# A change to a kernel

A Trainium2 kernel in raw Bass. Each change is traced through the code before it is run; then its result is given, and at the end why.

## The inputs

From the reference program:

~~~python
kernel_name = 'mk_adaln_d1_jaxref_r4_1663d6'
~~~

The reference program's inputs, by name, type and shape:

~~~text
L0_attn_hidden_states: float32 [2, 2048, 512]
L0_attn_in_proj_w: float32 [2048, 512]
L0_attn_conv_w: float32 [1024, 1, 4]
L0_attn_conv_b: float32 [1024]
L0_attn_x_proj_w: float32 [160, 1024]
L0_attn_dt_proj_w: float32 [1024, 128]
L0_attn_dt_proj_b: float32 [1024]
L0_attn_A_log: float32 [1024, 16]
L0_attn_D: float32 [1024]
L0_attn_out_proj_w: float32 [512, 1024]
L0_ffn_factors: float32 [8, 512, 512]
L0_ffn_bias: float32 [512]
L0_c: float32 [2, 512]
L0_wmod: float32 [512, 3072]
~~~

## The kernel

This version passes the check below. Parts that the changes do not touch are left out, as marked.

~~~python
from contextlib import ExitStack
import math
import concourse.bass as bass
from concourse import mybir
F32 = mybir.dt.float32
ALU = mybir.AluOpType
ACT = mybir.ActivationFunctionType
P = 128
BATCH, SEQ, DIM = 2, 2048, 512
E, N, TAPS, RANK_DT = 1024, 16, 4, 128
RANK = 8
EPS = 1e-5
ROWS = 256
LB = ROWS // P
CHUNKS = BATCH * SEQ // ROWS
KD = DIM // P
KE = E // P
PAIRS = KE // 2
UNITS = N * PAIRS
STEPS = UNITS // 2
HALF = E // 2
RING = 4
UB_RING = 8
CONV_B, DT_B, SKIP, A_AT = TAPS, TAPS + 1, TAPS + 2, TAPS + 3
CHAN = A_AT + N
SA, CA, SB, CB = range(4)
STAGED = [0, 1, 2, 5, 3, 4] + list(range(1, RANK))
MODS = 6
A_JOBS, C_JOBS = (8, 9), 7
def wait(eng, sem, value):
    if not (isinstance(value, int) and value <= 0):
        eng.wait_ge(sem, value)
def build(nc, x, win_t, xp_t, dt_t, wo_t, chan, cond_t, wmod, factors, bias, out):
    x_rows = x.rearrange("b (n t p) d -> b n p t d", t=LB, p=P)
# ... lines 35 to 40 left out
    b_dram = nc.dram_tensor("b_scratch", (2, N * ROWS), F32).ap()
    with ExitStack() as ctx:
        def sb(name, shape):
            return ctx.enter_context(nc.sbuf_tensor(name, shape, F32))
        def bank(name):
            return ctx.enter_context(nc.psum_tensor(name, [P, 512], F32))
        def sem(name):
            return ctx.enter_context(nc.semaphore(name))
# ... lines 49 to 53 left out
        ga = sb("ga", [P, BATCH, DIM])
        gb = sb("gb", [P, BATCH, DIM])
# ... lines 56 to 88 left out
        xc = sb("xc", [P, LB, DIM])
        yg = sb("yg", [P, KE, ROWS])
        z2 = pre_z[:, 0:LB * DIM].rearrange("p (t d) -> p t d", t=LB)
# ... lines 92 to 100 left out
        bank_a = [bank(f"bank_a{i}") for i in range(2)]
        bank_c = [bank(f"bank_c{i}") for i in range(2)]
        ub_made, decay_made, scanned, turned = sem("ub_made"), sem("decay_made"), sem("scanned"), sem("turned")
        summed, carried = sem("summed"), sem("carried")
        ub_product, seam_decay, seam_made, seam_zeroed = sem("ub_product"), sem("seam_decay"), sem("seam_made"), sem("seam_zeroed")
        a_full = [sem(f"a_full{i}") for i in range(2)]
        a_free = [sem(f"a_free{i}") for i in range(2)]
        c_full = [sem(f"c_full{i}") for i in range(2)]
        c_free = [sem(f"c_free{i}") for i in range(2)]
        xa_loaded, bn_a, stats_a, norm_a, z_a = sem("xa_loaded"), sem("bn_a"), sem("stats_a"), sem("norm_a"), sem("z_a")
        pre_made, tap_done, tanh_h_made, skip_made = sem("pre_made"), sem("tap_done"), sem("tanh_h_made"), sem("skip_made")
        soft_exp, soft_ln, dt_made, u_made = sem("soft_exp"), sem("soft_ln"), sem("dt_made"), sem("u_made")
        b_stored, h_copied = sem("b_stored"), sem("h_copied")
        b_loaded = [sem(f"b_loaded{i}") for i in range(2)]
        xc_loaded, bn_c, stats_c, norm_c, z_c = sem("xc_loaded"), sem("bn_c"), sem("stats_c"), sem("norm_c"), sem("z_c")
        tanh_g_made, o_scaled, f_scaled, out_stored = sem("tanh_g_made"), sem("o_scaled"), sem("f_scaled"), sem("out_stored")
        small_loaded, win_h_loaded, xp_loaded, late_loaded = sem("small_loaded"), sem("win_h_loaded"), sem("xp_loaded"), sem("late_loaded")
        stage_loaded = [sem(f"stage_loaded{i}") for i in range(2)]
        stage_used = [sem(f"stage_used{i}") for i in range(2)]
        consts_made, rate_exp, cond_tanh, prep = sem("consts_made"), sem("rate_exp"), sem("cond_tanh"), sem("prep")
        bias_scaled = sem("bias_scaled")
        mods_made, rows_abs, rows_sign, rows_made, ident_set = sem("mods_made"), sem("rows_abs"), sem("rows_sign"), sem("rows_made"), sem("ident_set")
        block = ctx.enter_context(nc.Block())
        def rounds(eng, one_round):
            one_round(0, 0, 0, None)
            with eng.Fori(0, CHUNKS // 2 - 1) as i:
                one_round(2 * i + 1, 1, i + 1, i)
                one_round(2 * i + 2, 0, i + 1, i)
            one_round(CHUNKS - 1, 1, None, CHUNKS // 2 - 1)
        @block.sync
        def _(sp):
            def load_stage(j):
                src = wmod_v[STAGED[j]] if j < MODS else fac_v[STAGED[j]]
                if j >= 2:
                    sp.wait_ge(stage_used[j % 2], j // 2)
                if j == 3:
                    sp.wait_ge(a_full[0], A_JOBS[0])
                    sp.wait_ge(a_full[1], A_JOBS[1])
                sp.dma_start(staged[j % 2], src).then_inc(stage_loaded[j % 2], 16)
            def store_b(c, par):
                sp.wait_ge(a_free[1], A_JOBS[1] * c + 4)
                sp.dma_start(b_dram[par].rearrange("(n r) -> n r", n=N), bc_s[0:N, :]).then_inc(b_stored, 16)
            def load_b(c, par, h):
                wait(sp, ub_made, STEPS * (c - 1) + (h + 1) * STEPS // 2)
                sp.wait_ge(b_stored, 16 * c + 16)
                if isinstance(c, int) and c == 0 and h == 1:
                    sp.wait_ge(stage_used[0], 2)
                    sp.wait_ge(stage_used[1], 2)
                n0 = h * N // 2
                src = b_dram[par:par + 1, n0 * ROWS:(n0 + N // 2) * ROWS].to_broadcast([P, N * ROWS // 2])
                sp.dma_start(b_all[:, n0:n0 + N // 2, :].rearrange("p n r -> p (n r)"), src).then_inc(b_loaded[h], 16)
# ... lines 152 to 164 left out
            load_b(0, 0, 0)
            def one_round(c, par, la, lc):
                if la is not None:
                    sp.wait_ge(xa_loaded, 16)
# ... lines 169 to 171 left out
                    else:
                        sp.wait_ge(c_full[0], C_JOBS * (c - 1) + 1)
                    sp.dma_start(xa[:, :, :], x_rows[1 - par, la]).then_inc(xa_loaded, 16)
                if lc is not None:
                    sp.wait_ge(rows_made, 2 * BATCH)
                    wait(sp, out_stored, 16 * (c - 1))
                    sp.dma_start(xc[:, :, :], x_rows[1 - par, lc]).then_inc(xc_loaded, 16)
                if isinstance(c, int) and c == 0:
                    for j in range(2, 5):
                        load_stage(j)
                load_b(c, par, 1)
                if isinstance(c, int) and c == 0:
                    for j in range(5, len(STAGED)):
                        load_stage(j)
                if la is not None:
                    store_b(c + 1, 1 - par)
                    load_b(c + 1, 1 - par, 0)
                if lc is not None:
                    store_out(c - 1, 1 - par, lc)
            def store_out(c, par, lc):
                sp.wait_ge(c_free[0], C_JOBS * c + C_JOBS)
                sp.wait_ge(c_free[1], C_JOBS * c + C_JOBS)
                sp.dma_start(out_rows[par, lc], xc[:, :, :]).then_inc(out_stored, 16)
            rounds(sp, one_round)
            last = CHUNKS - 1
            sp.wait_ge(out_stored, 16 * last)
            sp.dma_start(xc[:, :, :], x_rows[1, CHUNKS // 2 - 1]).then_inc(xc_loaded, 16)
            store_out(last, 1, CHUNKS // 2 - 1)
            sp.wait_ge(out_stored, 16 * CHUNKS)
            sp.wait_ge(b_stored, 16 * CHUNKS)
        @block.gpsimd
        def _(pool):
            pool.memset(ident[:, :], 1.0).then_inc(ident_set, 1)
            pool.wait_ge(ident_set, 1)
            pool.affine_select(out=ident[:, :], in_=ident[:, :], compare_op=ALU.is_equal, fill=0.0, base=0,
                               pattern=[[-1, P]], channel_multiplier=1).then_inc(consts_made, 1)
            for i, value in enumerate((-0.5, EPS, -1.0)):
                last = pool.memset(small[:, i, :], value)
            last.then_inc(ident_set, 1)
            for b in range(BATCH):
                pool.memset(carry[b][:, :, :], 0.0)
                last = pool.memset(hist[b][:, :, :], 0.0)
            last.then_inc(consts_made, 1)
            pool.memset(ones_row[:, :], 1.0).then_inc(consts_made, 1)
            pool.wait_ge(ident_set, 2)
            def norm(c, mv, nrm, stats, chain, used):
                pool.wait_ge(stats, c + 1)
                wait(pool, used, c)
                pool.tensor_tensor(nrm[:, 0, :], mv[:, :, 1], small[:, 1, :], ALU.add).then_inc(chain, 1)
                pool.tensor_tensor(nrm[:, 1, :], mv[:, :, 0], small[:, 2, :], ALU.mult).then_inc(chain, 1)
                pool.wait_ge(chain, 4 * c + 2)
                pool.tensor_tensor(nrm[:, 2, :], nrm[:, 0, :], small[:, 0, :], ALU.pow).then_inc(chain, 1)
                pool.wait_ge(chain, 4 * c + 3)
                pool.tensor_tensor(nrm[:, 3, :], nrm[:, 1, :], nrm[:, 2, :], ALU.mult).then_inc(chain, 1)
            def norm_before(c):
                norm(c, mv_a, nrm_a, stats_a, norm_a, z_a)
            def norm_after(c):
                norm(c, mv_c, nrm_c, stats_c, norm_c, z_c)
            def make_u(c, par, h):
                k = slice(h * KE // 2, (h + 1) * KE // 2)
                pool.wait_ge(dt_made, 2 * c + h + 1)
                pool.tensor_tensor(u[par][:, k, :], dt[par][:, k, :], hc[:, k, :], ALU.mult).then_inc(u_made, 1)
            def make_seam(c, par):
                pool.wait_ge(seam_decay, c + 1)
                wait(pool, carried, STEPS * (c - 1))
                odd = carry[par][:, :, :].rearrange("p n (q j) -> p n q j", j=2)[:, :, :, 1]
                pool.tensor_tensor(seam[par][:, :, :], seam[par][:, :, :], odd, ALU.mult).then_inc(seam_made, 1)
            def make_ub(c, par, s):
                n, q, slot = s // 2, 2 * (s % 2), 2 * s % UB_RING
                if s == 0:
                    pool.wait_ge(u_made, 2 * c + 2)
                if s % (STEPS // 2) == 0:
                    pool.wait_ge(b_loaded[s // (STEPS // 2)], 16 * c + 16)
                wait(pool, scanned, UNITS * c + 2 * s - UB_RING + 2)
                product = ub[:, slot:slot + 2, :, :].rearrange("p g j r -> p (g j) r")
                pool.tensor_tensor(product, u[par][:, 2 * q:2 * q + 4, :],
                                   b_all[:, n:n + 1, :].to_broadcast([P, 4, ROWS]), ALU.mult).then_inc(ub_product, 1)
                if s == 0:
                    make_seam(c, par)
                    pool.wait_ge(seam_made, c + 1)
                pool.wait_ge(ub_product, STEPS * c + s + 1)
                first = ub[:, slot:slot + 2, 1, 0]
                pool.tensor_tensor(first, first, seam[par][:, n, q:q + 2], ALU.add).then_inc(ub_made, 1)
            norm_before(0)
            make_u(0, 0, 0)
            make_u(0, 0, 1)
            def one_round(c, par, la, lc):
                for s in range(STEPS):
                    make_ub(c, par, s)
                    if la is not None:
                        if s == 4:
                            norm_before(c + 1)
                        if s == 31:
                            make_u(c + 1, 1 - par, 0)
                            make_u(c + 1, 1 - par, 1)
                    if lc is not None and s == 21:
                        norm_after(c - 1)
            rounds(pool, one_round)
            norm_after(CHUNKS - 1)
        @block.scalar
        def _(act):
            def decays(c, par, g):
                n, q = g // PAIRS, g % PAIRS
                if g == 0:
                    act.wait_ge(dt_made, 2 * c + 2)
                wait(act, scanned, UNITS * c + g - 1)
                for j in range(2):
                    e = 2 * q + j
                    last = act.activation(decay[g % 2][:, j * ROWS + j:(j + 1) * ROWS], dt[par][:, e, j:], ACT.Exp,
                                          scale=decay_rate[:, e, n:n + 1])
                last.then_inc(decay_made, 1)
            def keep_carry(c, par, s):
                n, eh, slot = s // 2, s % 2, 2 * (s % 2)
                act.wait_ge(scanned, UNITS * c + 2 * s + 2)
                act.activation(carry[par][:, n, 4 * eh:4 * eh + 4].rearrange("p (a j) -> p a j", a=2),
                               state[:, slot:slot + 2, :, ROWS - 1], ACT.Copy).then_inc(carried, 1)
            def normalize(c, nrm, src, dst, chain, done):
                act.wait_ge(chain, 4 * c + 4)
                for t in range(LB):
                    last = act.activation(dst[:, t, :], src[:, t, :], ACT.Identity,
                                          bias=nrm[:, 3, t:t + 1], scale=nrm[:, 2, t:t + 1])
                last.then_inc(done, 1)
            def modulate(src, dst, j, b, shift, scale):
                for i in range(2):
                    k = 2 * j + i
                    last = act.activation(dst[:, k, :], src[:, i * ROWS:(i + 1) * ROWS], ACT.Identity,
                                          bias=mods[:, shift, k, b:b + 1], scale=mods[:, scale, k, b:b + 1])
                return last
            def z_before(c):
                normalize(c, nrm_a, xa, xa, norm_a, z_a)
            def modulate_before(c, par, j):
                act.wait_ge(a_full[j], A_JOBS[j] * c + 1)
                if not isinstance(c, int) or c >= 2:
                    act.wait_ge(c_full[1], C_JOBS * (c - 2) + 2)
                modulate(bank_a[j], hT[par], j, par, SA, CA).then_inc(a_free[j], 1)
            def copy_h(c, par, q):
                i, bk = q % 2, bank_a[q % 2]
                h = bk[:, :].rearrange("p (j r) -> p j r", j=2)
                pair = slice(2 * q, 2 * q + 2)
                act.wait_ge(a_full[i], A_JOBS[i] * c + 2 + q // 2)
                wait(act, tap_done, 6 * (4 * c + q - 1))
                step = 3 * (PAIRS * c + q)
                act.activation(pre[i][:, :, 0:TAPS - 1], hist[par][:, pair, :], ACT.Copy).then_inc(h_copied, 1)
                act.activation(pre[i][:, :, TAPS - 1:], h, ACT.Copy).then_inc(h_copied, 1)
                act.wait_ge(h_copied, step + 1)
                act.activation(hist[par][:, pair, :], h[:, :, ROWS - TAPS + 1:], ACT.Copy).then_inc(h_copied, 1)
                act.wait_ge(h_copied, step + 3)
                for j in range(2):
                    e = 2 * q + j
                    last = act.activation(h[:, j, :], h[:, j, :], ACT.Identity,
                                          bias=conv[:, e, TAPS:TAPS + 1], scale=conv[:, e, TAPS - 1:TAPS])
                last.then_inc(pre_made, 1)
            def tanh_before(c, q):
                act.wait_ge(tap_done, 6 * (4 * c + q + 1))
                if q == 0 and (not isinstance(c, int) or c >= 2):
                    act.wait_ge(c_free[1], C_JOBS * (c - 2) + 2)
                if q:
                    act.wait_ge(a_free[(q - 1) % 2], A_JOBS[(q - 1) % 2] * c + 2 + (q - 1) // 2)
                act.activation(tanh_s[:, :], bank_a[q % 2][:, :], ACT.Tanh).then_inc(tanh_h_made, 1)
            def skip(c, q):
                act.wait_ge(a_free[q % 2], A_JOBS[q % 2] * c + 2 + q // 2)
                if not isinstance(c, int) or c >= 2:
                    act.wait_ge(c_full[1], C_JOBS * (c - 2) + 5)
                if isinstance(c, int) and c == 1:
                    act.wait_ge(stage_used[1], len(STAGED) // 2)
                for e in (2 * q, 2 * q + 1):
                    last = act.activation(yg[:, e, :], hc[:, e, :], ACT.Identity, scale=ch[:, e, SKIP:SKIP + 1])
                last.then_inc(skip_made, 1)
            def copy_dt(c):
                act.wait_ge(a_full[0], A_JOBS[0] * c + 4)
                act.activation(dtr[:, :], bank_a[0][:, 0:ROWS], ACT.Copy).then_inc(a_free[0], 1)
            def copy_b_c(c):
                act.wait_ge(a_full[1], A_JOBS[1] * c + 4)
                wait(act, b_stored, 16 * c)
                act.activation(bc_s[:, :], bank_a[1][0:2 * N, 0:ROWS], ACT.Copy).then_inc(a_free[1], 1)
            def copy_c(c, par):
                act.wait_ge(a_full[1], A_JOBS[1] * c + 7)
                if not isinstance(c, int) or c >= 2:
                    act.wait_ge(summed, STEPS * (c - 1))
                turned_bc = bank_a[1][:, 0:LB * 2 * N].rearrange("p (t n) -> p t n", t=LB)
                act.activation(c_rows[par][:, :, :], turned_bc[:, :, N:], ACT.Copy).then_inc(a_free[1], 1)
            def split_dt(c, par, q):
                act.wait_ge(a_full[q % 2], A_JOBS[q % 2] * c + 5 + q // 2)
                if not isinstance(c, int) or c >= 2:
                    act.wait_ge(ub_made, STEPS * (c - 1))
                for j in range(2):
                    e, src = 2 * q + j, bank_a[q % 2][:, j * ROWS:(j + 1) * ROWS]
                    act.activation(dt[par][:, e, :], src, ACT.Relu, bias=ch[:, e, DT_B:DT_B + 1])
                    last = act.activation(u[par][:, e, :], src, ACT.Abs, bias=ch[:, e, DT_B:DT_B + 1])
                last.then_inc(a_free[q % 2], 1)
            def soft_exps(c, par):
                act.wait_ge(a_free[0], A_JOBS[0] * c + 6)
                act.wait_ge(a_free[1], A_JOBS[1] * c + 6)
                act.activation(u[par][:, :, :], u[par][:, :, :], ACT.Exp, scale=-1.0).then_inc(soft_exp, 1)
            def soft_logs(c, par):
                act.wait_ge(soft_exp, c + 1)
                for h in range(2):
                    k = slice(h * KE // 2, (h + 1) * KE // 2)
                    act.activation(u[par][:, k, :], u[par][:, k, :], ACT.Ln, bias=1.0).then_inc(soft_ln, 1)
            def seam_decays(c, par):
                act.wait_ge(dt_made, 2 * c + 2)
                wait(act, ub_made, STEPS * (c - 1))
                for q in range(PAIRS):
                    e = 2 * q + 1
                    last = act.activation(seam[par][:, :, q], decay_rate[:, e, :], ACT.Exp, scale=dt[par][:, e, 0:1])
                last.then_inc(seam_decay, 1)
            def start_acc(c, par, j):
                t, eh = j // 2, j % 2
                act.wait_ge(a_full[j % 2], A_JOBS[j % 2] * c + 7 + j % 2 + j // 2)
                if isinstance(c, int) and c == 1:
                    act.wait_ge(stage_used[0], (len(STAGED) + 1) // 2)
                act.activation(acc[par][:, t, eh * HALF:(eh + 1) * HALF], bank_a[j % 2][:, :],
                               ACT.Copy).then_inc(a_free[j % 2], 1)
            def tanh_gate(c, q):
                act.wait_ge(c_full[q % 2], C_JOBS * c + q // 2 + 1)
                if q == 0:
                    prepared = min(c + 1, CHUNKS - 1) if isinstance(c, int) else c + 1
                    act.wait_ge(b_stored, 16 * (prepared + 1))
                    act.wait_ge(a_full[1], A_JOBS[1] * prepared + 7)
                if q:
                    act.wait_ge(c_free[(q - 1) % 2], C_JOBS * c + (q - 1) // 2 + 1)
                act.activation(tanh_s[:, :], bank_c[q % 2][:, :], ACT.Tanh, scale=0.5).then_inc(tanh_g_made, 1)
            def z_after(c):
                if not isinstance(c, int) or c + 2 < CHUNKS:
                    act.wait_ge(tap_done, 6 * PAIRS * (c + 3))
                normalize(c, nrm_c, xc, z2, norm_c, z_c)
            def modulate_after(c, par, j):
                act.wait_ge(c_full[j], C_JOBS * c + 6)
                if j == 0 and not (isinstance(c, int) and c >= CHUNKS - 2):
                    act.wait_ge(a_full[0], A_JOBS[0] * (c + 2) + 1)
                    act.wait_ge(a_full[1], A_JOBS[1] * (c + 2) + 1)
                modulate(bank_c[j], h2T, j, par, SB, CB).then_inc(c_free[j], 1)
            def rows_absolute(i):
                act.wait_ge(stage_used[i], 2)
                wait(act, rows_made, BATCH * i)
                for b in range(BATCH):
                    last = act.activation(xc[:, b, :], bank_c[b][:, :], ACT.Abs)
                last.then_inc(rows_abs, 1)
# ... lines 410 to 436 left out
            def one_round(c, par, la, lc):
                first = isinstance(c, int) and c == 0
                for s in range(STEPS):
                    decays(c, par, 2 * s)
                    decays(c, par, 2 * s + 1)
                    if s:
                        keep_carry(c, par, s - 1)
                    elif not first:
                        keep_carry(c - 1, 1 - par, STEPS - 1)
                    if first and s in (2, 5):
                        rows_absolute(s // 3)
                    if la is not None:
                        if s == 3:
                            z_before(c + 1)
                        if s == 5:
                            modulate_before(c + 1, 1 - par, 0)
                            modulate_before(c + 1, 1 - par, 1)
                        if s in (8, 10, 13, 15):
                            copy_h(c + 1, 1 - par, {8: 0, 10: 1, 13: 2, 15: 3}[s])
                        if s in (9, 11, 14, 16):
                            tanh_before(c + 1, {9: 0, 11: 1, 14: 2, 16: 3}[s])
                        if s == 18:
                            skip(c + 1, 0)
                            skip(c + 1, 1)
                        if s == 19:
                            copy_dt(c + 1)
                        if s == 20:
                            copy_b_c(c + 1)
                            skip(c + 1, 2)
                            skip(c + 1, 3)
                        if 22 <= s <= 25:
                            split_dt(c + 1, 1 - par, s - 22)
                        if s == 26:
                            soft_exps(c + 1, 1 - par)
                        if s == 27:
                            copy_c(c + 1, 1 - par)
                            start_acc(c + 1, 1 - par, 0)
                            soft_logs(c + 1, 1 - par)
                        if s == 29:
                            start_acc(c + 1, 1 - par, 1)
                            start_acc(c + 1, 1 - par, 2)
                        if s == 31:
                            start_acc(c + 1, 1 - par, 3)
                            seam_decays(c + 1, 1 - par)
                    if lc is not None:
                        if s in (0, 2, 4):
                            tanh_gate(c - 1, {0: 1, 2: 2, 4: 3}[s])
# ... lines 484 to 499 left out
        def _(pe):
            def turn_states(c, g):
                s, q = g // 2, g % 2
                pe.wait_ge(scanned, UNITS * c + g + 1)
                if q == 0:
                    wait(pe, summed, STEPS * c + s)
                for j in range(2):
                    for t in range(LB):
                        at = (2 * q + j) * P
                        last = pe.transpose(turn[t][:, at:at + P], state[:, g % RING, j, t * P:(t + 1) * P], ident[:, :])
                last.then_inc(turned, 1)
            def turn_x(c, j):
                pe.wait_ge(z_a, c + 1)
                wait(pe, a_free[j], A_JOBS[j] * c)
                for i in range(2):
                    for t in range(LB):
                        k = 2 * j + i
                        last = pe.transpose(bank_a[j][:, i * ROWS + t * P:i * ROWS + (t + 1) * P],
                                            xa[:, t, k * P:(k + 1) * P], ident[:, :])
                last.then_inc(a_full[j], 1)
            def project_in(dst, full, hTc, m0, q, j):
                m = m0 + 2 * q + j
                for k in range(KD):
                    last = pe.matmul(dst[:, j * ROWS:(j + 1) * ROWS], win[:, k, m * P:(m + 1) * P], hTc[:, k, :],
                                     start=(k == 0), stop=(k == KD - 1))
                if j == 1:
                    last.then_inc(full, 1)
            def project_h(c, par, q, j):
                if j == 0:
                    pe.wait_ge(a_free[q % 2], A_JOBS[q % 2] * c + 1 + q // 2)
                    if q == 0:
                        pe.wait_ge(a_free[1], A_JOBS[1] * c + 1)
                project_in(bank_a[q % 2], a_full[q % 2], hT[par], 0, q, j)
            def project_dt(c, q):
                if q == 0:
                    pe.wait_ge(a_free[0], A_JOBS[0] * c + 3)
                    pe.wait_ge(a_free[1], A_JOBS[1] * c + 2)
                if q == PAIRS - 1:
                    pe.wait_ge(a_free[1], A_JOBS[1] * c + 3)
                for k in (2 * q, 2 * q + 1):
                    last = pe.matmul(bank_a[0][:, 0:ROWS], xp[:, k, 0:RANK_DT], hc[:, k, :], start=(k == 0), stop=(k == KE - 1))
                if q == PAIRS - 1:
                    last.then_inc(a_full[0], 1)
            def project_b_c(c, q):
                for k in (2 * q, 2 * q + 1):
                    last = pe.matmul(bank_a[1][0:2 * N, 0:ROWS], xp[:, k, RANK_DT:], hc[:, k, :],
                                     start=(k == 0), stop=(k == KE - 1))
                if q == PAIRS - 1:
                    last.then_inc(a_full[1], 1)
            def turn_b_c(c):
                for t in range(LB):
                    last = pe.transpose(bank_a[1][:, t * 2 * N:(t + 1) * 2 * N], bc_s[:, t * P:(t + 1) * P],
                                        ident[0:2 * N, 0:2 * N])
                last.then_inc(a_full[1], 1)
            def expand_dt(c, q):
                pe.wait_ge(a_free[q % 2], A_JOBS[q % 2] * c + 4 + q // 2)
                for j in range(2):
                    m = 2 * q + j
                    last = pe.matmul(bank_a[q % 2][:, j * ROWS:(j + 1) * ROWS], dtw[:, m * P:(m + 1) * P], dtr[:, :],
                                     start=True, stop=True)
                last.then_inc(a_full[q % 2], 1)
            def turn_skip(c, j):
                t, eh = j // 2, j % 2
                if j == 0:
                    pe.wait_ge(a_free[1], A_JOBS[1] * c + 6)
                pe.wait_ge(skip_made, PAIRS * c + 2 * eh + 2)
                pe.wait_ge(a_free[j % 2], A_JOBS[j % 2] * c + 6 + j % 2 + j // 2)
                for i in range(4):
                    last = pe.transpose(bank_a[j % 2][:, i * P:(i + 1) * P], yg[:, 4 * eh + i, t * P:(t + 1) * P],
                                        ident[:, :])
                last.then_inc(a_full[j % 2], 1)
            def project_gate(c, par, q, j):
                if j == 0:
                    wait(pe, c_free[q % 2], C_JOBS * c + q // 2)
                project_in(bank_c[q % 2], c_full[q % 2], hT[par], KE, q, j)
            def turn_sums(c, par, q):
                if q == 0:
                    pe.wait_ge(summed, STEPS * (c + 1))
                pe.wait_ge(c_free[q % 2], C_JOBS * c + 2 + q // 2)
                for j in range(2):
                    for t in range(LB):
                        m = 2 * q + j
                        last = pe.transpose(bank_c[q % 2][:, j * ROWS + t * P:j * ROWS + (t + 1) * P],
                                            acc[par][:, t, m * P:(m + 1) * P], ident[:, :])
                last.then_inc(c_full[q % 2], 1)
            def project_out(c, t, q):
                if q == 0:
                    pe.wait_ge(c_free[t], C_JOBS * c + 4)
                pe.wait_ge(c_free[q % 2], C_JOBS * c + 3 + q // 2)
                for k in (2 * q, 2 * q + 1):
                    last = pe.matmul(bank_c[t][:, :], yg[:, k, t * P:(t + 1) * P], wo[:, k, :],
                                     start=(k == 0), stop=(k == KE - 1))
                if q == PAIRS - 1:
                    last.then_inc(c_full[t], 1)
            def turn_z(c, j):
                pe.wait_ge(z_c, c + 1)
                pe.wait_ge(c_free[j], C_JOBS * c + 5)
                for i in range(2):
                    for t in range(LB):
                        k = 2 * j + i
                        last = pe.transpose(bank_c[j][:, i * ROWS + t * P:i * ROWS + (t + 1) * P],
                                            z2[:, t, k * P:(k + 1) * P], ident[:, :])
                last.then_inc(c_full[j], 1)
            def ffn_bias(c, t):
                pe.wait_ge(c_free[0], C_JOBS * c + 6)
                pe.wait_ge(c_free[1], C_JOBS * c + 6)
                pe.matmul(bank_c[t][:, :], ones_row[:, :], bias_row[:, :], start=True, stop=False)
            def project_ffn(c, t, ks):
                for k in ks:
                    last = pe.matmul(bank_c[t][:, :], h2T[:, k, t * P:(t + 1) * P], ffn[:, k, :],
                                     start=False, stop=(k == KD - 1))
                if k == KD - 1:
                    last.then_inc(c_full[t], 1)
            def mod_columns(j):
                pe.wait_ge(stage_loaded[j % 2], 16 * (j // 2 + 1))
# ... lines 615 to 655 left out
            def one_round(c, par, la, lc):
                first = isinstance(c, int) and c == 0
                for s in range(STEPS):
# ... lines 659 to 689 left out
                            turn_b_c(c + 1)
                        if s == 27:
                            turn_skip(c + 1, 1)
                            turn_skip(c + 1, 2)
                        if s == 29:
                            turn_skip(c + 1, 3)
                    if lc is not None:
                        if 0 <= s <= 2:
                            project_gate(c - 1, 1 - par, (s + 5) // 2, (s + 1) % 2)
                        if s == 3:
                            turn_sums(c - 1, 1 - par, 0)
                        if s == 5:
                            turn_sums(c - 1, 1 - par, 1)
                            turn_sums(c - 1, 1 - par, 2)
                        if s == 7:
                            turn_sums(c - 1, 1 - par, 3)
                    if la is not None and 5 <= s <= 8:
                        project_h(c + 1, 1 - par, (s - 5) // 2, (s - 5) % 2)
                    if lc is not None:
                        if 8 <= s <= 10:
                            project_out(c - 1, 0, s - 8)
                        if s == 13:
                            project_out(c - 1, 0, 3)
                        if s in (14, 15):
                            project_out(c - 1, 1, s - 14)
# ... lines 715 to 725 left out
                            project_ffn(c - 1, 0, (1, 2))
                        if s == 23:
                            project_ffn(c - 1, 0, (3,))
                            ffn_bias(c - 1, 1)
                            project_ffn(c - 1, 1, (0,))
                        if s == 24:
                            project_ffn(c - 1, 1, (1, 2))
                        if s == 25:
                            project_ffn(c - 1, 1, (3,))
                    if s in (26, 27, 29, 30):
                        project_gate(c, par, (s - 26) // 3, {26: 0, 27: 1, 29: 0, 30: 1}[s])
                    if s == 31:
                        project_gate(c, par, 2, 0)
                    if la is not None and s == 19:
                        expand_dt(c + 1, 0)
            rounds(pe, one_round)
            last = CHUNKS - 1
            project_gate(last, 1, 2, 1)
            project_gate(last, 1, 3, 0)
            project_gate(last, 1, 3, 1)
            for q in range(PAIRS):
                turn_sums(last, 1, q)
            for t in range(LB):
                for q in range(PAIRS):
                    project_out(last, t, q)
            turn_z(last, 0)
# ... lines 752 to 756 left out
        def _(dve):
            def scan(c, par, g):
                n, q = g // PAIRS, g % PAIRS
                dve.wait_ge(decay_made, UNITS * c + g + 1)
                if g % 2 == 0:
                    dve.wait_ge(ub_made, STEPS * c + g // 2 + 1)
                wait(dve, turned, UNITS * c + g - RING + 1)
                wait(dve, carried, STEPS * c + (g - RING) // 2 + 1)
                dve.tensor_tensor_scan(state[:, g % RING, :, :].rearrange("p j r -> p (j r)"), decay[g % 2][:, :],
                                       ub[:, g % UB_RING, :, :].rearrange("p j r -> p (j r)"),
                                       carry[par][:, n, 2 * q:2 * q + 1], ALU.mult, ALU.add).then_inc(scanned, 1)
            def add_states(c, par, s):
                n, eh = s // 2, s % 2
# ... lines 770 to 779 left out
            def stats(c, src, stat, bn, used):
                wait(dve, used, 4 * c)
                for t in range(LB):
                    last = dve.bn_stats(stat[:, t, :], src[:, t, :])
                last.then_inc(bn, 1)
            def means(stat, mv, done):
                for t in range(LB):
                    last = dve.bn_aggr(mv[:, t, :], stat[:, t, :])
                last.then_inc(done, 1)
            def stats_before(c):
                dve.wait_ge(xa_loaded, 16 * c + 16)
                stats(c, xa, stat_a, bn_a, norm_a)
            def taps(c, q):
                bk = bank_a[q % 2]
                dve.wait_ge(pre_made, PAIRS * c + q + 1)
                for k in range(TAPS - 1):
                    for j in range(2):
                        e, part = 2 * q + j, bk[:, j * ROWS:(j + 1) * ROWS]
                        if k:
                            dve.wait_ge(tap_done, 6 * (4 * c + q) + 2 * (k - 1) + j + 1)
                        dve.scalar_tensor_tensor(out=part, in0=pre[q % 2][:, j, k:k + ROWS], scalar=conv[:, e, k:k + 1],
                                                 in1=part, op0=ALU.mult, op1=ALU.add).then_inc(tap_done, 1)
            def silu_before(c, q):
                dve.wait_ge(tanh_h_made, PAIRS * c + q + 1)
                if q == 0:
                    wait(dve, u_made, 2 * c)
                    wait(dve, skip_made, PAIRS * c)
                dve.scalar_tensor_tensor(out=hc[:, 2 * q:2 * q + 2, :].rearrange("p k r -> p (k r)"), in0=tanh_s[:, :],
                                         scalar=1.0, in1=bank_a[q % 2][:, :], op0=ALU.add,
                                         op1=ALU.mult).then_inc(a_free[q % 2], 1)
            def add_dt(c, par, h):
                k = slice(h * KE // 2, (h + 1) * KE // 2)
                dve.wait_ge(soft_ln, 2 * c + h + 1)
                dve.tensor_tensor(dt[par][:, k, :], dt[par][:, k, :], u[par][:, k, :], ALU.add).then_inc(dt_made, 1)
            def silu_gate(c, q):
                if q == 0:
                    done = min(c + 2, CHUNKS) if isinstance(c, int) else c + 2
                    dve.wait_ge(a_full[0], A_JOBS[0] * done)
                    dve.wait_ge(a_full[1], A_JOBS[1] * done)
                dve.wait_ge(tanh_g_made, PAIRS * c + q + 1)
                dve.scalar_tensor_tensor(out=yg[:, 2 * q:2 * q + 2, :].rearrange("p k r -> p (k r)"), in0=tanh_s[:, :],
                                         scalar=1.0, in1=bank_c[q % 2][:, :], op0=ALU.add,
                                         op1=ALU.mult).then_inc(c_free[q % 2], 1)
            def gate_sums(c, q):
                dve.wait_ge(c_full[q % 2], C_JOBS * c + 3 + q // 2)
                part = yg[:, 2 * q:2 * q + 2, :].rearrange("p k r -> p (k r)")
                dve.tensor_tensor(part, bank_c[q % 2][:, :], part, ALU.mult).then_inc(c_free[q % 2], 1)
            def residual(c, t, job, gates, par, chain):
                dve.wait_ge(c_full[t], C_JOBS * c + job)
                dve.tensor_tensor(bank_c[t][:, :], bank_c[t][:, :], gates[:, par, :], ALU.mult).then_inc(chain, 1)
                dve.wait_ge(chain, LB * c + t + 1)
                dve.tensor_tensor(xc[:, t, :], bank_c[t][:, :], xc[:, t, :], ALU.add).then_inc(c_free[t], 1)
            def residual_mixer(c, par, t):
                if t == 0:
                    dve.wait_ge(xc_loaded, 16 * c + 16)
                residual(c, t, 5, ga, par, o_scaled)
            def stats_after(c):
                dve.wait_ge(c_free[0], C_JOBS * c + 5)
                dve.wait_ge(c_free[1], C_JOBS * c + 5)
                stats(c, xc, stat_c, bn_c, norm_c)
            def residual_ffn(c, par, t):
                residual(c, t, 7, gb, par, f_scaled)
            def copy_mods(j, kind):
                dve.wait_ge(stage_used[j % 2], j // 2 + 1)
                dst = mods[:, kind, :, :].rearrange("p k b -> p (k b)")
                one = 1.0 if kind in (CA, CB) else 0.0
                dve.tensor_scalar(dst, bank_c[0][:, 0:KD * BATCH], one, None, ALU.add).then_inc(mods_made, 1)
            def clamp_rows(i, gates, factor):
                dve.wait_ge(rows_abs, i + 1)
                for b in range(BATCH):
                    n = 2 * BATCH * i + 2 * b
                    g = gates[:, b, :]
                    dve.tensor_scalar(g, bank_c[b][:, :], 0.0, 2.0 * factor, ALU.is_ge, ALU.mult).then_inc(rows_sign, 1)
                    dve.wait_ge(rows_sign, n + 1)
                    dve.tensor_scalar(g, g, -factor, None, ALU.add).then_inc(rows_sign, 1)
                    dve.wait_ge(rows_sign, n + 2)
                    dve.scalar_tensor_tensor(out=g, in0=xc[:, b, :], scalar=0.25, in1=g, op0=ALU.max,
                                             op1=ALU.mult).then_inc(rows_made, 1)
            def add_factor(j):
                dve.wait_ge(stage_loaded[j % 2], 16 * (j // 2 + 1))
                if j > MODS:
                    dve.wait_ge(stage_used[(j - 1) % 2], (j - 1) // 2 + 1)
                dve.tensor_tensor(ffn[:, :, :], ffn[:, :, :], staged[j % 2], ALU.add).then_inc(stage_used[j % 2], 1)
            dve.wait_ge(cond_tanh, 1)
            dve.scalar_tensor_tensor(out=cond_s[:, :, :], in0=cond_s[:, :, :], scalar=1.0, in1=cond[:, :, :],
                                     op0=ALU.add, op1=ALU.mult).then_inc(prep, 1)
            dve.wait_ge(prep, 1)
            dve.tensor_scalar(cond_h[:, :, :], cond_s[:, :, :], 0.5, None, ALU.mult).then_inc(prep, 1)
            dve.tensor_scalar(conv[:, :, :], ch[:, :, 0:TAPS + 1], 0.5, None, ALU.mult).then_inc(prep, 1)
            stats_before(0)
            dve.wait_ge(bn_a, 1)
# ... lines 871 to 875 left out
            dve.wait_ge(rate_exp, 1)
            dve.tensor_scalar(decay_rate[:, :, :], decay_rate[:, :, :], -1.0, None, ALU.mult).then_inc(prep, 1)
            for i in range(2):
                last = dve.memset(decay[i][:, ROWS:ROWS + 1], 0.0)
# ... lines 880 to 888 left out
            def one_round(c, par, la, lc):
                first = isinstance(c, int) and c == 0
                for s in range(STEPS):
# ... lines 892 to 901 left out
                    if s:
                        add_states(c, par, s - 1)
                    elif not first:
                        add_states(c - 1, 1 - par, STEPS - 1)
                    if first:
                        if s in (2, 5):
                            clamp_rows(s // 3, *[(ga, 0.5), (gb, RANK ** -0.5)][s // 3])
                        if s in (7, 8):
                            copy_mods(s - 3, (SB, CB)[s - 7])
                        if MODS + 3 <= s < MODS + 2 + RANK:
                            add_factor(s - 3)
                        if s == MODS + 2 + RANK:
                            dve.wait_ge(late_loaded, 64)
                            dve.tensor_scalar(bias_row[:, :], bias_row[:, :], math.sqrt(RANK), None,
                                              ALU.mult).then_inc(bias_scaled, 1)
                    if lc is not None:
                        if s in (0, 2, 4):
                            silu_gate(c - 1, {0: 1, 2: 2, 4: 3}[s])
                        if s == 4:
                            gate_sums(c - 1, 0)
                        if s == 6:
                            gate_sums(c - 1, 1)
                            gate_sums(c - 1, 2)
                        if s == 8:
                            gate_sums(c - 1, 3)
                        if s in (15, 17):
                            residual_mixer(c - 1, 1 - par, s // 17)
                        if s == 17:
                            stats_after(c - 1)
                        if s in (25, 26):
                            residual_ffn(c - 1, 1 - par, s - 25)
                    if la is not None:
                        if s == 1:
                            stats_before(c + 1)
                        if s in (8, 10, 13, 15):
                            taps(c + 1, {8: 0, 10: 1, 13: 2, 15: 3}[s])
                        if s in (9, 11, 14, 16):
                            silu_before(c + 1, {9: 0, 11: 1, 14: 2, 16: 3}[s])
                        if s == 28:
                            add_dt(c + 1, 1 - par, 0)
# ... lines 942 to 944 left out
            rounds(dve, one_round)
            last = CHUNKS - 1
            add_states(last, 1, STEPS - 1)
            for q in range(1, PAIRS):
                silu_gate(last, q)
            for q in range(PAIRS):
                gate_sums(last, q)
            residual_mixer(last, 1, 0)
            residual_mixer(last, 1, 1)
            stats_after(last)
            dve.wait_ge(bn_c, CHUNKS)
            means(stat_c, mv_c, stats_c)
            residual_ffn(last, 1, 0)
            residual_ffn(last, 1, 1)
def kernel(**inputs):
    import numpy as np
    import concourse.bacc as bacc
    from concourse.bass_utils import run_bass_kernel_spmd
    def tiles(a):
        a = np.asarray(a)
        return a.reshape(a.shape[0] // P, P, -1).transpose(1, 0, 2)
    at = {k.removeprefix("L0_"): np.asarray(v) for k, v in inputs.items()}
    chan = np.concatenate([tiles(at[k]) for k in ("attn_conv_w", "attn_conv_b", "attn_dt_proj_b", "attn_D", "attn_A_log")], axis=2)
    arrays = {
        "x": at["attn_hidden_states"], "win_t": at["attn_in_proj_w"].T, "xp_t": at["attn_x_proj_w"].T,
        "dt_t": at["attn_dt_proj_w"].T, "wo_t": at["attn_out_proj_w"].T, "chan": chan,
        "cond_t": tiles(at["c"].T), "wmod": at["wmod"], "factors": at["ffn_factors"], "bias": at["ffn_bias"],
    }
    arrays = {k: np.ascontiguousarray(v) for k, v in arrays.items()}
    nc = bacc.Bacc("TRN2", target_bir_lowering=False, num_devices=1)
    args = [nc.dram_tensor(k, v.shape, mybir.dt.from_np(v.dtype), kind="ExternalInput").ap() for k, v in arrays.items()]
    out = nc.dram_tensor("out", (BATCH, SEQ, DIM), F32, kind="ExternalOutput").ap()
    build(nc, *args, out)
    r = run_bass_kernel_spmd(nc, [arrays], core_ids=[0])
    return r.results[0]["out"]
~~~

## The check

Each version is built for the chip and then run in the instruction-level simulator with its race detector on. The run must end, and the outputs must be finite and agree with the reference within bounds. A version can fail by a data race, a semaphore race, a deadlock, NaN or inf, wrong values, a read of memory that it has not written, or a refusal by the build. The simulator fills memory that was never written with NaN and refuses most reads of bytes that still belong to an earlier tile.

## Change 1, to the kernel above

~~~diff
--- before.py
+++ after.py
@@ -109,11 +109,12 @@
         c_free = [sem(f"c_free{i}") for i in range(2)]
         xa_loaded, bn_a, stats_a, norm_a, z_a = sem("xa_loaded"), sem("bn_a"), sem("stats_a"), sem("norm_a"), sem("z_a")
         pre_made, tap_done, tanh_h_made, skip_made = sem("pre_made"), sem("tap_done"), sem("tanh_h_made"), sem("skip_made")
+        pair_read = sem("pair_read")
         soft_exp, soft_ln, dt_made, u_made = sem("soft_exp"), sem("soft_ln"), sem("dt_made"), sem("u_made")
         b_stored, h_copied = sem("b_stored"), sem("h_copied")
         b_loaded = [sem(f"b_loaded{i}") for i in range(2)]
         xc_loaded, bn_c, stats_c, norm_c, z_c = sem("xc_loaded"), sem("bn_c"), sem("stats_c"), sem("norm_c"), sem("z_c")
-        tanh_g_made, o_scaled, f_scaled, out_stored = sem("tanh_g_made"), sem("o_scaled"), sem("f_scaled"), sem("out_stored")
+        tanh_g_made, o_scaled, result_made, out_stored = sem("tanh_g_made"), sem("o_scaled"), sem("result_made"), sem("out_stored")
         small_loaded, win_h_loaded, xp_loaded, late_loaded = sem("small_loaded"), sem("win_h_loaded"), sem("xp_loaded"), sem("late_loaded")
         stage_loaded = [sem(f"stage_loaded{i}") for i in range(2)]
         stage_used = [sem(f"stage_used{i}") for i in range(2)]
@@ -189,8 +190,7 @@
                 if lc is not None:
                     store_out(c - 1, 1 - par, lc)
             def store_out(c, par, lc):
-                sp.wait_ge(c_free[0], C_JOBS * c + C_JOBS)
-                sp.wait_ge(c_free[1], C_JOBS * c + C_JOBS)
+                sp.wait_ge(result_made, c + 1)
                 sp.dma_start(out_rows[par, lc], xc[:, :, :]).then_inc(out_stored, 16)
             rounds(sp, one_round)
             last = CHUNKS - 1
@@ -227,6 +227,10 @@
                 norm(c, mv_a, nrm_a, stats_a, norm_a, z_a)
             def norm_after(c):
                 norm(c, mv_c, nrm_c, stats_c, norm_c, z_c)
+            def add_ffn(c):
+                pool.wait_ge(c_free[0], C_JOBS * (c + 1))
+                pool.wait_ge(c_free[1], C_JOBS * (c + 1))
+                pool.tensor_tensor(xc[:, :, :], xc[:, :, :], z2[:, :, :], ALU.add).then_inc(result_made, 1)
             def make_u(c, par, h):
                 k = slice(h * KE // 2, (h + 1) * KE // 2)
                 pool.wait_ge(dt_made, 2 * c + h + 1)
@@ -266,8 +270,11 @@
                             make_u(c + 1, 1 - par, 1)
                     if lc is not None and s == 21:
                         norm_after(c - 1)
+                    if lc is not None and s == 29:
+                        add_ffn(c - 1)
             rounds(pool, one_round)
             norm_after(CHUNKS - 1)
+            add_ffn(CHUNKS - 1)
         @block.scalar
         def _(act):
             def decays(c, par, g):
@@ -309,6 +316,8 @@
                 h = bk[:, :].rearrange("p (j r) -> p j r", j=2)
                 pair = slice(2 * q, 2 * q + 2)
                 act.wait_ge(a_full[i], A_JOBS[i] * c + 2 + q // 2)
+                if not isinstance(c, int) or c >= 3:
+                    act.wait_ge(result_made, c - 2)
                 wait(act, tap_done, 6 * (4 * c + q - 1))
                 step = 3 * (PAIRS * c + q)
                 act.activation(pre[i][:, :, 0:TAPS - 1], hist[par][:, pair, :], ACT.Copy).then_inc(h_copied, 1)
@@ -331,7 +340,10 @@
             def skip(c, q):
                 act.wait_ge(a_free[q % 2], A_JOBS[q % 2] * c + 2 + q // 2)
                 if not isinstance(c, int) or c >= 2:
-                    act.wait_ge(c_full[1], C_JOBS * (c - 2) + 5)
+                    if q < PAIRS - 1:
+                        act.wait_ge(pair_read, (PAIRS - 1) * (c - 2) + q + 1)
+                    else:
+                        act.wait_ge(c_full[1], C_JOBS * (c - 2) + 5)
                 if isinstance(c, int) and c == 1:
                     act.wait_ge(stage_used[1], len(STAGED) // 2)
                 for e in (2 * q, 2 * q + 1):
@@ -455,15 +467,13 @@
                             copy_h(c + 1, 1 - par, {8: 0, 10: 1, 13: 2, 15: 3}[s])
                         if s in (9, 11, 14, 16):
                             tanh_before(c + 1, {9: 0, 11: 1, 14: 2, 16: 3}[s])
-                        if s == 18:
-                            skip(c + 1, 0)
-                            skip(c + 1, 1)
+                        if s in (17, 18):
+                            skip(c + 1, 2 * (s - 17))
+                            skip(c + 1, 2 * (s - 17) + 1)
                         if s == 19:
                             copy_dt(c + 1)
                         if s == 20:
                             copy_b_c(c + 1)
-                            skip(c + 1, 2)
-                            skip(c + 1, 3)
                         if 22 <= s <= 25:
                             split_dt(c + 1, 1 - par, s - 22)
                         if s == 26:
@@ -589,6 +599,8 @@
                 for k in (2 * q, 2 * q + 1):
                     last = pe.matmul(bank_c[t][:, :], yg[:, k, t * P:(t + 1) * P], wo[:, k, :],
                                      start=(k == 0), stop=(k == KE - 1))
+                if t == LB - 1 and q < PAIRS - 1:
+                    last.then_inc(pair_read, 1)
                 if q == PAIRS - 1:
                     last.then_inc(c_full[t], 1)
             def turn_z(c, j):
@@ -696,13 +708,8 @@
                     if lc is not None:
                         if 0 <= s <= 2:
                             project_gate(c - 1, 1 - par, (s + 5) // 2, (s + 1) % 2)
-                        if s == 3:
-                            turn_sums(c - 1, 1 - par, 0)
-                        if s == 5:
-                            turn_sums(c - 1, 1 - par, 1)
-                            turn_sums(c - 1, 1 - par, 2)
-                        if s == 7:
-                            turn_sums(c - 1, 1 - par, 3)
+                        if 4 <= s <= 7:
+                            turn_sums(c - 1, 1 - par, s - 4)
                     if la is not None and 5 <= s <= 8:
                         project_h(c + 1, 1 - par, (s - 5) // 2, (s - 5) % 2)
                     if lc is not None:
@@ -732,8 +739,8 @@
                             project_ffn(c - 1, 1, (1, 2))
                         if s == 25:
                             project_ffn(c - 1, 1, (3,))
-                    if s in (26, 27, 29, 30):
-                        project_gate(c, par, (s - 26) // 3, {26: 0, 27: 1, 29: 0, 30: 1}[s])
+                    if s in (26, 27, 28, 30):
+                        project_gate(c, par, (s - 26) // 2, {26: 0, 27: 1, 28: 0, 30: 1}[s])
                     if s == 31:
                         project_gate(c, par, 2, 0)
                     if la is not None and s == 19:
@@ -824,21 +831,20 @@
                 dve.wait_ge(c_full[q % 2], C_JOBS * c + 3 + q // 2)
                 part = yg[:, 2 * q:2 * q + 2, :].rearrange("p k r -> p (k r)")
                 dve.tensor_tensor(part, bank_c[q % 2][:, :], part, ALU.mult).then_inc(c_free[q % 2], 1)
-            def residual(c, t, job, gates, par, chain):
-                dve.wait_ge(c_full[t], C_JOBS * c + job)
-                dve.tensor_tensor(bank_c[t][:, :], bank_c[t][:, :], gates[:, par, :], ALU.mult).then_inc(chain, 1)
-                dve.wait_ge(chain, LB * c + t + 1)
-                dve.tensor_tensor(xc[:, t, :], bank_c[t][:, :], xc[:, t, :], ALU.add).then_inc(c_free[t], 1)
             def residual_mixer(c, par, t):
                 if t == 0:
                     dve.wait_ge(xc_loaded, 16 * c + 16)
-                residual(c, t, 5, ga, par, o_scaled)
+                dve.wait_ge(c_full[t], C_JOBS * c + 5)
+                dve.tensor_tensor(bank_c[t][:, :], bank_c[t][:, :], ga[:, par, :], ALU.mult).then_inc(o_scaled, 1)
+                dve.wait_ge(o_scaled, LB * c + t + 1)
+                dve.tensor_tensor(xc[:, t, :], bank_c[t][:, :], xc[:, t, :], ALU.add).then_inc(c_free[t], 1)
             def stats_after(c):
                 dve.wait_ge(c_free[0], C_JOBS * c + 5)
                 dve.wait_ge(c_free[1], C_JOBS * c + 5)
                 stats(c, xc, stat_c, bn_c, norm_c)
-            def residual_ffn(c, par, t):
-                residual(c, t, 7, gb, par, f_scaled)
+            def scale_ffn(c, par, t):
+                dve.wait_ge(c_full[t], C_JOBS * c + 7)
+                dve.tensor_tensor(z2[:, t, :], bank_c[t][:, :], gb[:, par, :], ALU.mult).then_inc(c_free[t], 1)
             def copy_mods(j, kind):
                 dve.wait_ge(stage_used[j % 2], j // 2 + 1)
                 dst = mods[:, kind, :, :].rearrange("p k b -> p (k b)")
@@ -917,19 +923,14 @@
                     if lc is not None:
                         if s in (0, 2, 4):
                             silu_gate(c - 1, {0: 1, 2: 2, 4: 3}[s])
-                        if s == 4:
-                            gate_sums(c - 1, 0)
-                        if s == 6:
-                            gate_sums(c - 1, 1)
-                            gate_sums(c - 1, 2)
-                        if s == 8:
-                            gate_sums(c - 1, 3)
+                        if 5 <= s <= 8:
+                            gate_sums(c - 1, s - 5)
                         if s in (15, 17):
                             residual_mixer(c - 1, 1 - par, s // 17)
                         if s == 17:
                             stats_after(c - 1)
                         if s in (25, 26):
-                            residual_ffn(c - 1, 1 - par, s - 25)
+                            scale_ffn(c - 1, 1 - par, s - 25)
                     if la is not None:
                         if s == 1:
                             stats_before(c + 1)
@@ -954,8 +955,8 @@
             stats_after(last)
             dve.wait_ge(bn_c, CHUNKS)
             means(stat_c, mv_c, stats_c)
-            residual_ffn(last, 1, 0)
-            residual_ffn(last, 1, 1)
+            scale_ffn(last, 1, 0)
+            scale_ffn(last, 1, 1)
 def kernel(**inputs):
     import numpy as np
     import concourse.bacc as bacc
~~~

### Trace

1. The diff, hunk by hunk.
 - New semaphore `pair_read`; `f_scaled` becomes `result_made`.
 - `store_out` waits on `result_made >= c + 1` instead of both `c_free`.
 - Pool gains `add_ffn` (xc += z2), issued at s == 29 and in the tail.
 - `copy_h` gains `result_made >= c - 2` for c >= 3 or dynamic c.
 - `skip` waits on `pair_read` for q < 3; the skips move to s = 17 and 18.
 - `project_out` increments `pair_read` for t == 1, q < 3.
 - `turn_sums` moves to s = 4..7 and `project_gate(c, 1, 0)` from s = 29 to 28.
 - DVE: `residual` is inlined for the mixer; `scale_ffn` writes z2 from bank_c times gb; `gate_sums` moves to s = 5..8.

2. Operand legality. `add_ffn` reads xc and z2 on Pool, both [P, 2, 512] F32 in SBUF, with no PSUM operand. `scale_ffn` reads one PSUM operand and gb from SBUF, and writes SBUF. Both are legal. One 2-input Pool op covers 1024 elements. No tensor is added.

3. Does z2 alias something live? `z2 = pre_z[:, 0:LB * DIM]`, and the old `z_after` wait on `tap_done >= 6 * PAIRS * (c + 3)` indicates that pre lives in pre_z. For `z_after(c)`, chunk c+2's taps must be finished. At round r, c = r-1: z_after waits for taps of chunk r+1, issued at s = 8..15 of round r. z2 is then written by ACT, read by PE in `turn_z`, written by `scale_ffn(r-1)` at s = 25, 26, and read by Pool at 29. The next pre write is `copy_h(r+2)` in round r+1, s = 8.

4. Is that pre write held behind the Pool read? `copy_h(C)` waits `result_made >= C - 2`, with C = r+2 giving r. `add_ffn(r-1)` makes result_made r. Exact. For C = 3 (round 2): needs 1, made by add_ffn(0) in round 1. C = 2 (round 1): dynamic c, since the loop runs rounds 1..14; copy_h(2i+2) at i = 0 waits for result_made >= 0, which holds. Round 0 uses C = 1, an int, with no wait. In round 15 la is None. Closed.

5. Is DVE's write of z2 ordered after PE's reads in turn_z? `scale_ffn(c, t)` waits `c_full[t] >= 7c + 7`. c_full counts per chunk: gate 2, sums 2 (4), project_out 5, turn_z 6, ffn 7. The ffn increment comes from a matmul later than both turn_z jobs on PE: `ffn_bias(c, t)` waits c_free[0] and c_free[1] >= 7c+6, which come from `modulate_after` after c_full[j] >= 7c+6, the turn_z completions. ACT's write of z2 precedes z_c, which turn_z waited on. Next chunk's z2 write by ACT: `z_after(c+1)` follows copy_h(c+3) in ACT order, which waited for result_made >= c+1. For late chunks without copy_h, z_after(14) runs in round 15, where la is None: it must follow add_ffn(13)'s read. Its chain: round 14 includes copy_h(15), which waits result_made >= 13, that is add_ffn(12) only. Then z_after(14) waits `norm_c`, by Pool `norm_after(14)` at s = 21 of round 15, after add_ffn(13) in Pool program order at s = 29 of round 14. Is Pool completion ordered? norm_after(14) depends on stats_after(14), hence `residual_mixer(14)`, which waits `xc_loaded >= 16*15`. SP loads xc for chunk 14 after `out_stored >= 16*14`, and store_out(13) waited `result_made >= 14`. This is a genuine semaphore chain. The same chain covers z_after(15) through the tail load.

6. xc: who else touches it between? The mixer writes xc[:, t]; stats read; z_after reads xc through ACT; Pool add_ffn reads and writes xc. Pool waits c_free[0], c_free[1] >= 7(c+1), incremented by scale_ffn. c_free per chunk: gate 2, sums 4, mixer 5, modulate 6, scale_ffn 7. The seventh follows ffn, which follows modulate and turn_z, hence z_c, hence ACT's read of xc. DVE's bn_stats read precedes scale_ffn, with bn_c feeding means, stats_c, norm_c, z_c. Ordered.

7. The `c_free` wait on Pool: could the count pass 7(c+1) early or be ambiguous? A per-bank semaphore increments in chained order, and project_gate of c+1 waits 7(c+1) before more jobs. In the FFN job the old residual's PSUM multiply is gone, and the increment now sits on the single reader of bank_c. Sound.

8. Pool/SP deadlock: add_ffn(c-1) at s = 29 of round c needs scale_ffn at s = 26 on DVE, after ffn matmuls at s = 25 on PE. Does DVE reach s = 26 without Pool s > 29? Scan at step s needs ub_made up to s only, so Pool is not behind. ACT's copy_h(c+1) at s = 8 of round c needs result_made of chunk c-2, c-1 values: add_ffn(c-2) in the preceding round's s = 29, which Pool passes before ub of round c. Closed. SP's store_out then waits while its remaining work is not needed earlier: load_b(c+1, 0) is issued before store_out, and the next xa load follows it. Pool's s = 30, 31 do not depend on SP.

9. `skip` writes: yg pairs q of chunk C are written after project_out(C-2, 1, q) read them. pair_read is 3 per chunk: wait 3(C-2)+q+1. For C = 2, q = 0: 1, the first increment. project_out(., 0) precedes on PE and matmuls complete in program order per the Trainium skill, so t = 0's reads of the pair have finished too; q = 3 uses c_full[1] >= 7(C-2)+5. But are skip(C)'s writes later than others, such as gate_sums writes? gate_sums(C-2) preceded project_out through c_free. Good.

10. Timing in the step order: in round r, C = r+1, project_out(r-1, 1, q) is at PE s = 14, 15 and unprinted steps for q = 2, 3. ACT at s = 17 waits pair_read 3(r-1)+1 and +2; at s = 18 +3 and c_full[1]. The q = 2, 3 placement is left out. Formerly skip(0) at s = 18 waited c_full[1] job 5, and residual_mixer t = 1 at DVE s = 17 waits for the same, so project_out(.,1,3) does not need ACT work past s = 18. Skips q = 2, 3 wait a_free after silu_before q = 2, 3, at DVE s = 14 and 16.

11. Does silu q = 3 at DVE s = 16 need ACT after s = 17? It needs tanh_before(3) at ACT s = 16. skip(C, 1) at ACT s = 17 waits a_free[1] >= 9C+2, from silu q = 1. skip(C, 3) at 18 needs a_free[1] 9C+3. No cycle. Could PE's project_out q = 3 before s = 18 wait on ACT s >= 17? It waits on c_free sums, on DVE s = 8. turn_states waits on scans, whose decays(s+1) precede. ACT s = 17 decays need scanned 2·17; a lag of one or two steps allows it.

12. Moving skip earlier: is hc stable, and is skip_made expected by turn_skip? Counts stay 4 per chunk in order q = 0..3; turn_skip's waits 4C+2 and 4C+4 remain the same. `silu_before` q = 0 waits skip_made >= 4C for reuse of hc. In round 0 the c == 1 branch waits `stage_used[1] >= len(STAGED)//2`, with 13 entries giving 6. Staged j = 11 is the sixth odd use, by add_factor(j) at DVE s = j+3 = 14. Formerly at s = 18, now at 17; stage j = 11 is before 17 either way.

13. turn_sums and gate_sums positions. turn_sums(q) at PE s = 4..7; gate_sums at DVE s = 5..8. turn_sums(c, 0) waits c_free[0] >= 7c+2, from silu_gate q = 2 at DVE s = 2; q = 1 needs silu_gate(3) at DVE s = 4, against PE s = 5. q = 2 at PE s = 6 needs c_free[0] 7c+3, gate_sums(0) at DVE s = 5; q = 3 at s = 7 needs gate_sums(1) at s = 6. Each precedes. DVE gate_sums(3) at s = 8 needs turn_sums(3) at PE s = 7. project_out q = 0 at PE s = 8 needs c_free[0] 7c+4, gate_sums(2), DVE s = 7. A DVE step s needs PE turned of about s-2, so no cycle.

14. project_gate(c, 1, 0) at s = 28 waits c_free[1] >= 7c, from scale_ffn(c-1, 1) at DVE s = 26. At s = 26 project_gate(c, 0, 0) waits c_free[0] >= 7c, DVE s = 25. The mapping (s-26)//2 gives 26, 27 → q = 0 and 28 → 1, 30 → 2. At s = 30 that calls project_gate with q = (30-26)//2 = 2 and j = 1, whereas the old code gave (30-26)//3 = 1, j = 1.

15. Follow this. Round c now issues: q0 j0, q0 j1, q1 j0, then q2 j1 at s = 30, and q2 j0 at s = 31. q1 j1 is never issued in a round. The next round's `(s + 5) // 2, (s + 1) % 2` for s = 0..2 gives (2,1), (3,0), (3,1), so (1,1) is nowhere. c_full[1]'s first increment belongs to q1 j1. c_full[0] receives q0 j1, then q2 j1 at s = 30.

16. Consequences. For chunk 0: `tanh_gate(0, 1)` in round 1, ACT s = 0, waits c_full[1] >= 1. The next c_full[1] increment is project_gate(0, 3, 1) in PE s = 2 of round 1, behind project_gate(0, 3, 0), which waits c_free[1] >= 1, from silu_gate q = 1, needing tanh_gate(0, 1). A cycle, provided the prep uses of c_free/c_full are not preloading them, which baseline counts starting at zero confirm.

17. Anything earlier? tanh_gate q = 0 waits c_full[0] >= 1, met. At s = 30, project_gate(0, 2, 1) has j == 1, so it takes no wait on c_free and writes bank_c[0][:, 256:512]. Chunk 0's q = 0 gate output may still be being read there by tanh_gate(0, 0) or silu_gate(0, 0), whose positions are partly left out. Nothing printed makes PE wait for c_free[0] >= 1 before that write. The j = 0 matmul that carries it comes only at s = 31.

18. Which is met first? The unguarded write at s = 30 of round 0 precedes the hang in round 1. tanh_gate(0, 0) waits `a_full[1] >= 9*1 + 7`, reached after turn_b_c(1), around PE s = 26, and then ACT reads bank_c[0] while silu_gate reads it later. If placed at about s = 30, 31, which the s in (0, 2, 4) pattern suggests, nothing orders these reads against PE's s = 30 matmuls.

19. Forecast. The tail's and Pool's new accesses close by result_made, but the `// 2` mapping drops pair (1, 1) and puts (2, 1) into a bank that DVE still reads. The race on bank_c[0] comes first in program time; the deadlock on c_full[1] is certain in round 1 if the race goes unreported. With the race detector on, an unordered PE write against DVE reads in one PSUM bank is the earlier failure.

Verdict before the run: it fails with a data race (chance of passing: 2 in 100).

### Result

The version failed with a data race.

~~~text
PsumBankConflict: PSUM bank conflict (core 0): PE WRITE(bank_c0) and the earlier DVE READ(bank_c0) both use PSUM bank 6, partitions 0-31, and nothing orders them: the earlier instruction is DVE instruction #222 and engine PE is only synchronized with DVE instructions through #221.
Prior Instruction I-6835 : DVE TensorScalarPtr wait:S[tanh_g_made]>=1 out=[dt.float32@yg_set:[[2048, 128], [1, 512]]] in=[dt.float32@tanh_s_set:[[512, 128], [1, 512]], 1, dt.float32@bank_c0_set:[[512, 128], [1, 512]]] op0=AluOpType.add reverse0=False op1=AluOpType.mult reverse1=False apply_transpose=False is_tensor_scalar_addr=False is_scalar_tensor_tensor=True is_tensor_tensor_scan=False negate_second_output=False  update:S[c_free0]++1
Current Instruction I-4028 :  PE Matmult out=[dt.float32@bank_c0_set+256:[[512, 128], [1, 256]]] in=[dt.float32@hT0_set:[[1024, 128], [1, 256]], dt.float32@win_set+1664:[[8192, 128], [1, 128]]] start_tensor_calc=True stop_tensor_calc=False tile_size=(128, 128) tile_position=(0, 0) 
~~~

## Trying a fix

Steps 14, 17 and 18 found it: PE's write at `bank_c0_set+256`, weights from column 1664 (m = 13, so q 2, j 1), meets DVE #222, `silu_gate(0, 0)`; PE knows DVE only through #221. Step 28 must start pair 1 and step 30 finish it.

~~~diff
--- before.py
+++ after.py
@@ -741,5 +741,5 @@
                             project_ffn(c - 1, 1, (3,))
                     if s in (26, 27, 28, 30):
-                        project_gate(c, par, (s - 26) // 2, {26: 0, 27: 1, 28: 0, 30: 1}[s])
+                        project_gate(c, par, s // 28, {26: 0, 27: 1, 28: 0, 30: 1}[s])
                     if s == 31:
                         project_gate(c, par, 2, 0)
~~~

`s // 28` gives pairs 0, 0, 1, 1, so step 30 writes the upper half of `bank_c[1]`, behind the `c_free[1]` wait of step 28. Pair 2 then starts at step 31 with its own wait, and `c_full[1]` gets its first increment again. The remaining risk is a fault hidden until now in the reuse of `z2`, in `pair_read` or in the moved sums; their printed waits and counts close, with some placements left out. Chance of passing: 88 in 100.

The patched version passed the check.

The run confirms that the remapped pair orders the write, and shows no second fault; it tests the version as a whole and proves no single hunk, and the patched version was not run on a chip. The patch cures the fault: pair 1 again gets both halves and its `c_full[1]` increment. It adds no wait and gives up nothing of the change. The same map stands nowhere else in the printed lines.

## Why change 1 failed

`project_gate` waits on `c_free` only under `if j == 0`, so a half 1 is guarded only by its own pair's half 0 earlier in PE's order. Before the change, `(s - 26) // 3` over 26, 27, 29 and 30 gave 0, 0, 1, 1. The change's `(s - 26) // 2` over 26, 27, 28 and 30 gave 0, 0, 1, 2, so half 1 of pair 2 was issued at s = 30, ahead of its half 0 at s = 31.

A chip is harmed too: the Trainium skill's PSUM page makes simultaneous TensorE and VectorE access to one bank and quadrant a `PSUM_COLLISION`, and a write landing before the read replaces pair 0's gate columns.

The trace in hindsight. The forecast was right. Steps 14, 15 and 17 decided it, and they hold: "30 that calls project_gate with q = (30-26)//2 = 2 and j = 1", a call that "takes no wait on c_free". Step 1 described only the move from s = 29 to 28 and left the changed divisor to step 14. Steps 16 to 18 reasoned partly from positions left out, those of `tanh_gate(0, 0)`, `silu_gate(0, 0)` and `turn_b_c(1)` among them; the result settles that the DVE read is unordered with the matmul. The ACT read is not named in the message. The hang of step 16 was not reached, since the race stopped the run first; the patched version, with (1, 1) restored, does not have it.

To carry over. When a change reschedules calls through an arithmetic map from step to (pair, half), tabulate every (pair, half) produced, check that each is issued exactly once, and check that a call whose wait sits only in the j == 0 branch still follows its own j == 0 call.
